# A change to a kernel

A Trainium2 kernel in raw Bass. Each change is traced through the code before it is run; then its result is given, and at the end why.

## The inputs

From the reference program:

~~~python
kernel_name = 'mk_flamingo_gated_d1_seqx_r8_ec2f2a'
~~~

The reference program's inputs, by name, type and shape:

~~~text
x: float32 [32, 56, 512]
ctx_4096: float32 [32, 1500, 512]
mask_SxS2_bk0: bool [56, 1500]
g_xattn: float32 [1]
g_ffn: float32 [1]
L0_xattn_w_q: float32 [512, 512]
L0_xattn_w_k: float32 [128, 512]
L0_xattn_w_v: float32 [128, 512]
L0_xattn_w_out: float32 [512, 512]
L0_ffn_gate_w: float32 [513, 3]
L0_ffn_gate_b: float32 [3]
L0_ffn_w1: float32 [3, 512, 512]
L0_ffn_b1: float32 [3, 512]
L0_ffn_w2: float32 [3, 512, 512]
L0_ffn_b2: float32 [3, 512]
~~~

## The kernel

This version passes the check below. Parts that the changes do not touch are left out, as marked.

~~~python
from contextlib import ExitStack
import concourse.bass as bass
from concourse import mybir
ALU = mybir.AluOpType
ACT = mybir.ActivationFunctionType
AX = mybir.AxisListType
F32 = mybir.dt.float32
BF16 = mybir.dt.bfloat16
I32 = mybir.dt.int32
U8 = mybir.dt.uint8
F16 = mybir.dt.float16
U32 = mybir.dt.uint32
P = 128
WIN = 32
S = P // WIN
LN_EPS = 1e-5
BIG = 1e30
# ... lines 18 to 21 left out
PLAN = (
# ... lines 23 to 32 left out
LEAD_PLAN = (
# ... lines 34 to 36 left out
BANK = {item: bank for item, bank, _ in PLAN + LEAD_PLAN}
def flamingo_block(nc, x, ctx_rows, mask, g_attn, g_ffn, wq, wk, wv, wo, gate_w, gate_r, gate_b, w1, b1, w2, b2, out):
    TOK, DM = x.shape
    NBATCH, KEYS, _ = ctx_rows.shape
    NQ = TOK // NBATCH
    U = 2 * NQ
    DUOS = TOK // (2 * U)
    NB = NBATCH // DUOS
    KC = DM // P
# ... lines 46 to 51 stand in the diff
    LAST = KEYS - WIN
    assert NB == 4 and S * J == NG and HP * J * P == 512
    def present(duo_kind, D):
        return {"lead": ("next",), "first": ("this", "next", "prep"), "mid": ("this", "next", "prev"),
                "last": ("this", "prev"), "tail": ("prev",)}[D].count(duo_kind) > 0
    def in_turn(turn, bank, before=None):
        n = 0
        for item, b, kind in (LEAD_PLAN if turn == "lead" else PLAN):
# ... lines 60 to 64 left out
        def __init__(self, kind, D, second=False):
            self.kind, self.D, self.second = kind, D, second
            self.this, self.next, self.prev = (present(k, kind) for k in ("this", "next", "prev"))
        def before(self, item, bank=None):
# ... lines 69 to 90 left out
    WINDOWS = KEYS // WIN
    OVERLAP = (WINDOWS + 1) * WIN - KEYS
# ... lines 93 to 96 left out
    with ExitStack() as stack:
        def sb(name, shape, dt=F32):
            return stack.enter_context(nc.sbuf_tensor(name, shape, dt))
        def sem(name):
            return stack.enter_context(nc.semaphore(name))
        bank = [stack.enter_context(nc.psum_tensor(f"bank{i}", [P, 512], F32)) for i in range(8)]
        WQ, WO, W1, W2 = 0, KC, KC + HG, KC + HG + NE * KC
# ... lines 104 to 108 left out
        b1_sb = sb("b1_sb", [P, NE, KC])
# ... lines 110 to 113 left out
        N_Q, N_O, N_W1, N_ACT, N_W2, NORMS = 0, 2, 3, 3 + NE, 3 + 2 * NE, 3 + 3 * NE
# ... lines 115 to 117 left out
        scale = sb("scale", [P, NORMS])
        unscale = sb("unscale", [P, NORMS])
        un_q = sb("un_q", [P, 2])
        un_up = sb("un_up", [P, NE + 1])
        un_down = sb("un_down", [P, NE])
        un_o = sb("un_o", [P, 1])
        ones = sb("ones", [P, P])
        gr_sb = sb("gr_sb", [U, NE])
        gb_sb = sb("gb_sb", [U, NE])
        gains = sb("gains", [U, 2])
# ... lines 128 to 133 stand in the diff
        vision_sel = sb("vision_sel", [U, 2, NQ])
        first_sel = sb("first_sel", [U, 2, NQ])
        minus_half = sb("minus_half", [P, NORMS])
        eps_col = sb("eps_col", [U, 2])
# ... lines 138 to 151 stand in the diff
        VB = sb("VB", [P, NB, J, OC])
        x_sb = sb("x_sb", [U, 2, DM])
        ln1_st = sb("ln1_st", [U, 2, 6])
        ln1_mv = sb("ln1_mv", [U, 2, 2])
# ... lines 156 to 162 stand in the diff
        O_sb = sb("O_sb", [U, NB, HP * J, OC])
        O_rec = sb("O_rec", [U, NB, HP * J, S])
        On = sb("On", [U, NB, HP * J, S, DH])
        on_junk = sb("on_junk", [U, 2, DM], BF16)
        on_sq = sb("on_sq", [U, 2])
        on_all = sb("on_all", [P, 2])
# ... lines 169 to 171 left out
        OT = sb("OT", [P, 2, 2, HG, 2, NQ], F16)
# ... lines 173 to 192 left out
        coef = sb("coef", [U, 2, NE])
        coef_down = sb("coef_down", [U, 2, NE])
        b2_part = sb("b2_part", [U, 2, DM])
        b2_sum = sb("b2_sum", [U, 2, DM])
        y = sb("y", [U, 2, DM])
        g_ctx = sb("g_ctx", [P, DM])
# ... lines 199 to 211 stand in the diff
        w1_loaded = sem("w1_loaded")
        norms_summed = sem("norms_summed")
        norm_step = sem("norm_step")
        norms_ready = sem("norms_ready")
        roots_ready = sem("roots_ready")
# ... lines 217 to 228 left out
        consts_ready = sem("consts_ready")
# ... lines 230 to 235 left out
        alive_ready = sem("alive_ready")
        bias_ready = sem("bias_ready")
# ... lines 238 to 250 left out
        on_ready = sem("on_ready")
        on_squared = sem("on_squared")
# ... lines 253 to 275 left out
        g_pe = sem("g_pe")
# ... lines 277 to 281 left out
        def full(eng, turn, item):
            eng.wait_ge(bank_full[BANK[item]], turn.before(item) + 1)
            return bank_free[BANK[item]]
        def taken(eng, turn, item):
            eng.wait_ge(bank_free[BANK[item]], turn.before(item) + 1)
# ... lines 287 to 292 stand in the diff
        def carried(eng):
            eng.sem_inc(waits_carried, 1)
        def general(eng, flag, D, body):
            with eng.If(flag > 0):
                with eng.Fori(0, WINDOWS) as c:
                    body(D * (WINDOWS + 1) + c, c * WIN, False)
# ... lines 299 to 307 stand in the diff
            start = sp.value_load(verdict_i[0:1, 0:1], min_val=0, max_val=LAST)
            flag = sp.value_load(verdict_i[0:1, 1:2], min_val=0, max_val=1)
            def load_context(N):
                for b in range(NB):
                    sp.dma_start(ctx_sb[WIN * b:WIN * (b + 1), :], ctx_v[N, b, bass.ds(start, WIN), :]).then_inc(ctx_loaded, 16)
            def body(turn, ahead=True):
                D = turn.D
                if turn.this:
                    if turn.kind != "first":
                        sp.wait_ge(ln2_stats, 2 * D)
                        carried(sp)
                    sp.dma_start(xr[:], x_v[D]).then_inc(xr_loaded, 16)
                if turn.kind == "first":
                    sp.dma_start(w_slots[:, W1 + 2:W2 + 2, :], w1).then_inc(w1_loaded, 16)
                    sp.dma_start(w_slots[:, W2 + 2:CHUNKS + 2, :], w2).then_inc(w2_loaded, 16)
                if ahead:
                    sp.wait_ge(ctx_read, D + 2)
                    carried(sp)
                    load_context(D + 2)
                    sp.wait_ge(xn_ready, 2 * (D + 2))
                    carried(sp)
                    sp.dma_start(x_sb[:], x_v[D + 2]).then_inc(x_loaded, 16)
                if turn.this:
                    def window(n, first_key, last):
                        sp.wait_ge(g_pe, n * G_PE + 1)
                        carried(sp)
                        for b in range(NB):
                            sp.dma_start(g_ctx[WIN * b:WIN * (b + 1), :],
                                         ctx_v[D, b, bass.ds(first_key, WIN), :]).then_inc(g_loaded, 16)
                    general(sp, flag, D, window)
                if turn.prev:
                    sp.wait_ge(y_ready, 2 * D)
                    carried(sp)
                    sp.dma_start(out_v[D - 1], y[:]).then_inc(y_stored, 16)
            sp.sem_inc(y_stored, 1)
            load_context(0)
            sp.dma_start(w_slots[:, WO + 2:W1 + 2, :], wo).then_inc(wo_loaded, 16)
# ... lines 345 to 351 left out
            sp.wait_ge(y_stored, 16 * DUOS + 1)
        @block.gpsimd
        def _(pool):
            steps = [0]
            g = nc.gpsimd
            def norm_one(N):
                pool.wait_ge(ln1_mean, 2 * N + 2)
                g.tensor_tensor(ln1_r[:, 0, :], ln1_mv[:, :, 1], eps_col[:], ALU.add).then_inc(ln1_step, 1)
# ... lines 360 to 362 left out
                g.tensor_tensor(ln1_r[:, 2, :], ln1_r[:, 1, :], alive[:].broadcast_to([U, 2]), ALU.mult).then_inc(ln1_rstd, 1)
# ... lines 364 to 366 left out
            def lead_norm():
                pool.wait_ge(alive_ready, 1)
                norm_one(0)
                roots(0, N_Q, N_O)
            def made(ins):
                steps[0] += 1
                ins.then_inc(setup_pool, 1)
                pool.wait_ge(setup_pool, steps[0])
            def keep(t, op, fill, base, pattern, mult):
                made(g.affine_select(out=t, in_=t, compare_op=op, fill=fill, base=base, pattern=pattern,
                                     channel_multiplier=mult))
            g.memset(minus_half[:], -0.5)
# ... lines 379 to 385 stand in the diff
            lead_norm()
            g.memset(group_sel[:], 1.0)
            g.memset(s_sel[:], 1.0)
# ... lines 389 to 395 stand in the diff
            keep(s_sel[:], ALU.is_ge, 0.0, 0, [[-WIN, S]], 1)
            keep(s_sel[:], ALU.is_ge, 0.0, WIN - 1, [[WIN, S]], -1)
            keep(text_sel[:], ALU.is_ge, 0.0, -VIS, [[-NQ, 2], [0, NQ]], 1)
            keep(text_sel[:], ALU.is_ge, 0.0, NQ - 1, [[NQ, 2], [0, NQ]], -1)
            keep(vision_sel[:], ALU.is_ge, 0.0, 0, [[-NQ, 2], [0, NQ]], 1)
            keep(vision_sel[:], ALU.is_ge, 0.0, VIS - 1, [[NQ, 2], [0, NQ]], -1)
            keep(first_sel[:], ALU.not_equal, 1.0, 0, [[-NQ, 2], [0, NQ]], 1)
            for values in (g_VB, VB):
                last = g.tensor_copy(values[:, :, :, S * DH:].rearrange("p b j s -> p (b j) s"),
                                     s_sel[:].unsqueeze(1).broadcast_to([P, NB * J, S]))
            last.then_inc(consts_ready, 1)
            def body(turn):
                D = turn.D
                def finish(u):
                    taken(pool, turn, f"dn{NE * u + NE - 1}")
                    g.tensor_tensor(y[:, u, :], y[:, u, :], b2_sum[:, u, :], ALU.add).then_inc(y_ready, 1)
                if turn.next and turn.kind != "lead":
                    norm_one(D + 1)
                if turn.this:
                    for u in range(2):
# ... lines 416 to 420 left out
                        last.then_inc(on_ready, 1)
# ... lines 422 to 425 left out
                if turn.prev:
                    pool.wait_ge(coef_ready, D)
                    for u in range(2):
                        for e in range(NE):
                            n = 10 * (D - 1) + 5 * u + 2 * e
                            g.tensor_tensor((b2_part if e else b2_sum)[:, u, :], b2_sb[:, e, :],
                                            coef[:, u, e:e + 1].broadcast_to([U, DM]), ALU.mult).then_inc(b2_step, 1)
                            if e == 0:
                                pool.wait_ge(b2_step, n + 1)
                            else:
                                pool.wait_ge(b2_step, n)
                                g.tensor_tensor(b2_sum[:, u, :], b2_sum[:, u, :], b2_part[:, u, :], ALU.add).then_inc(b2_step, 1)
                                pool.wait_ge(b2_step, n + 1)
                    finish(0)
                if turn.this:
                    for u in range(2):
                        pool.wait_ge(ln2_mean, 2 * D + u + 1)
                        g.tensor_tensor(ln2_r[:, u, 0:1], ln2_mv[:, u, 1:2], eps_col[:, 0:1], ALU.add).then_inc(ln2_step, 1)
# ... lines 444 to 451 left out
        def _(sca):
            a = nc.scalar
            sca.dma_start(gw_sb[:], gate_w).then_inc(gate_loaded, 16)
            for dst, src in ((b1_sb[:], b1), (gr_sb[:], gate_r.broadcast_to([U, NE])),
# ... lines 456 to 458 left out
                sca.dma_start(dst, src).then_inc(small_loaded, 16)
            squared = [0]
            def square_sum(col, src):
                n = src.free_size()
                if squared[0]:
                    sca.wait_ge(norms_summed, squared[0])
                a.activation(squares[:, 0:n], src, ACT.Square, accum_out=sq[:, col:col + 1]).then_inc(norms_summed, 1)
                squared[0] += 1
            def slots(c0, n):
                return w_slots[:, c0 + 2:c0 + 2 + n, :].rearrange("p c n -> p (c n)")
            def round_weights(c0, c1, n):
                sca.wait_ge(scales_ready, n)
                for c in range(c0, c1):
                    if c >= 2:
                        sca.wait_ge(w_lo, c - 1)
                    a.activation(w_split[:, c, 0, :], w_slots[:, c + 2, :], ACT.Copy,
                                 scale=scale_of(c)).then_inc(w_hi, 1)
            sca.wait_ge(gate_loaded, 16)
            square_sum(N_Q + 1, gw_sb[:])
            sca.wait_ge(wq_loaded, 16)
            square_sum(N_Q, slots(WQ, KC))
            round_weights(WQ, WO, 1)
            def body(turn):
                D = turn.D
                def exps(b):
                    taken(sca, turn, f"S{b}")
                    a.activation(probs[:, b], probs[:, b], ACT.Exp).then_inc(probs_ready, 1)
                def up(i, func, bias, unscale):
                    full(sca, turn, f"up{i}")
                    if i >= 2:
                        sca.wait_ge(act_ready, 6 * (D - 1) + i - 1)
                    for m in range(2):
                        k = 2 * (i % 2) + m
                        ins = a.activation(act_t[:, i % 2, m, :], bank[BANK[f"up{i}"]][:, m * 2 * U:(m + 1) * 2 * U], func,
                                           bias=bias[:, k:k + 1], scale=unscale)
                    return ins
                def round_act(i, src):
                    e, half = divmod(i, 2)
                    a.activation(act[:, 0, e, 2 * half:2 * half + 2, :].rearrange("p m t -> p (m t)"),
                                 src[:, i % 2].rearrange("p m t -> p (m t)"), ACT.Copy,
                                 scale=scale[:, N_ACT + e:N_ACT + e + 1]).then_inc(act_hi, 1)
                def turned_x():
                    for u in range(2):
# ... lines 502 to 513 stand in the diff
                    a.activation(tanh_g[:], gains[:], ACT.Tanh).then_inc(gains_ready, 1)
                    a.activation(b1_half[:], b1_sb[:, 2, :], ACT.Copy, scale=0.5).then_inc(gains_ready, 1)
                    sca.wait_ge(verdict_ready, 1)
                    flags.append(sca.value_load(verdict_i[0:1, 1:2], min_val=0, max_val=1))
                if turn.next:
# ... lines 519 to 524 stand in the diff
                        full(sca, turn, f"hT{u}")
                        a.activation(hT[:, 0, :, u, :], bank[BANK[f"hT{u}"]][:, 0:KC * U].rearrange("p (k t) -> p k t", k=KC),
                                     ACT.Copy, scale=LN_SCALE).then_inc(hT_hi, 1)
                if turn.this:
                    exps(0)
                    exps(1)
                if turn.prev:
                    for i in (0, 1):
                        up(i, ACT.Tanh, b1_sb[:, 0, :], un_up[:, 0:1]).then_inc(bank_free[BANK[f"up{i}"]], 1)
# ... lines 534 to 551 stand in the diff
                if turn.second:
                    round_weights(W2, W2 + KC, 3)
                if turn.this:
                    def window(n, first_key, last):
                        sca.wait_ge(g_pe, n * G_PE + 2)
                        a.activation(g_ctxT[:].rearrange("p k n -> p (k n)"), bank[0][:], ACT.Copy).then_inc(g_act, 1)
                        for b in range(NB):
                            sca.wait_ge(g_dve, n * G_DVE + 3 + 6 * b + 5)
# ... lines 560 to 562 left out
                if turn.prev:
                    for i in (2, 3):
                        up(i, ACT.Gelu, b1_sb[:, 1, :], un_up[:, 1:2]).then_inc(bank_free[BANK[f"up{i}"]], 1)
# ... lines 566 to 568 left out
                if turn.second:
                    round_weights(W2 + KC, W2 + 2 * KC, 3)
                if turn.next and turn.kind != "lead":
                    turned_x()
                if turn.second:
                    round_weights(W2 + 2 * KC, CHUNKS, 3)
# ... lines 575 to 590 stand in the diff
                if turn.this:
                    sca.wait_ge(on_scaled, D + 1)
                    for u in range(2):
                        full(sca, turn, f"OT{u}")
                        for b in range(2):
                            last = a.activation(OT[:, 0, u, :, b, :],
                                                bank[BANK[f"OT{u}"]][:, b * HG * NQ:(b + 1) * HG * NQ].rearrange("p (c q) -> p c q", c=HG),
                                                ACT.Copy, scale=on_scale[:, u:u + 1])
                        last.then_inc(OT_hi, 1)
                if turn.kind == "first":
                    round_weights(W1, W1 + KC, 2)
                    sca.wait_ge(w2_loaded, 16)
                    for e in range(NE):
                        square_sum(N_W2 + e, slots(W2 + e * KC, KC))
                if turn.this:
                    for u in range(2):
                        sca.wait_ge(h_ready, 2 * D + u + 1)
                        a.activation(h_abs[:, u, :], h[:, u, :], ACT.Abs, accum_out=h_sum[:, u:u + 1]).then_inc(h_summed, 1)
# ... lines 609 to 613 left out
        def _(dve):
# ... lines 615 to 617 left out
            def step(ins):
                steps[0] += 1
                ins.then_inc(mask_step, 1)
                dve.wait_ge(mask_step, steps[0])
            def norm_stats(u, src, st, mv, stats, mean, n):
                v.bn_stats(st[:, u, :], src[:, u, :]).then_inc(stats, 1)
# ... lines 624 to 627 left out
            def nstep(ins):
                norm_steps[0] += 1
                ins.then_inc(norm_step, 1)
# ... lines 631 to 636 left out
            def split_weights(c0, c1):
                for c in range(c0, c1):
                    dve.wait_ge(w_hi, c + 1)
                    v.scalar_tensor_tensor(w_split[:, c, 1, :], w_slots[:, c + 2, :], scale_of(c),
                                           w_split[:, c, 0, :], ALU.mult, ALU.subtract).then_inc(w_lo, 1)
            def normalise(N):
                dve.wait_ge(ln1_rstd, N + 1)
                for u in range(2):
                    v.tensor_scalar(xn[:, u, :], x_sb[:, u, :], ln1_mv[:, u, 0:1], ln1_r[:, 2, u:u + 1],
# ... lines 646 to 663 stand in the diff
            dve.sem_inc(norms_ready, 1)
            step(v.tensor_reduce(ends[:, 1:2], seen_at, AX.X, ALU.max))
            v.tensor_scalar(ends[:, 0:1], ends[:, 0:1], -1.0, None, ALU.mult)
            v.memset(verdict[:], 0.0).then_inc(ends_ready, 1)
            scales(0, N_Q, N_O)
            v.tensor_scalar(un_q[:, 0:1], unscale[:, N_Q:N_Q + 1], DH ** -0.5 / LN_SCALE, None, ALU.mult)
            v.tensor_scalar(un_q[:, 1:2], unscale[:, N_Q + 1:N_Q + 2], 1.0 / LN_SCALE, None, ALU.mult).then_inc(scales_ready, 1)
# ... lines 671 to 674 left out
            step(v.tensor_scalar(verdict[:, 4:5], verdict[:, 3:4], float(LAST), None, ALU.min))
            step(v.tensor_tensor(verdict[:, 5:6], verdict[:, 0:1], verdict[:, 1:2], ALU.add))
            step(v.tensor_scalar(verdict[:, 5:6], verdict[:, 5:6], float(-KEYS - WIN), None, ALU.add))
            step(v.tensor_scalar(verdict[:, 6:7], verdict[:, 2:3], 1.0, None, ALU.add))
            step(v.tensor_tensor(verdict[:, 5:6], verdict[:, 5:6], verdict[:, 6:7], ALU.max))
            step(v.tensor_scalar(verdict[:, 5:6], verdict[:, 5:6], 0.0, None, ALU.is_gt))
# ... lines 681 to 688 stand in the diff
                    free = full(dve, turn, f"xT{u}")
                    dve.wait_ge(xT_hi, 2 * (turn.D + 1) + u + 1)
                    v.scalar_tensor_tensor(xnT[:, 1, :, u, :], bank[BANK[f"xT{u}"]][:, 0:KC * U].rearrange("p (k t) -> p k t", k=KC),
                                           LN_SCALE, xnT[:, 0, :, u, :], ALU.mult, ALU.subtract).then_inc(free, 1)
            turned_x(lead)
# ... lines 694 to 704 stand in the diff
                    for s in range(S):
                        last = v.tensor_copy(dst[WIN * s:WIN * (s + 1), b, :, DH * s:DH * (s + 1)],
                                             src[WIN * b:WIN * (b + 1), :, s, :])
                return last
            def body(turn):
                D = turn.D
                def scores(b):
                    src = bank[b][0:U, :].rearrange("p (t k) -> p t k", k=WIN)
                    free = full(dve, turn, f"S{b}")
                    v.tensor_reduce(top[:, b, :], src, AX.X, ALU.max).then_inc(top_ready, 1)
                    dve.wait_ge(top_ready, NB * D + b + 1)
                    v.tensor_tensor(probs[:, b], src, top[:, b, :].unsqueeze(2).broadcast_to([U, HP * J * S, WIN]),
                                    ALU.subtract).then_inc(free, 1)
                def take_probs(b):
                    free = full(dve, turn, f"PT{b}")
                    v.tensor_copy(PT[:, b].rearrange("p t q -> p (t q)"), bank[b][:, 0:HP * J * U]).then_inc(free, 1)
                def take_output(b):
                    free = full(dve, turn, f"O{b}")
                    v.tensor_copy(O_sb[:, b].rearrange("p t c -> p (t c)"), bank[b][0:U, 0:HP * J * OC]).then_inc(free, 1)
                def down(i):
                    u, e = divmod(i, NE)
                    free = full(dve, turn, f"dn{i}")
                    if e:
                        taken(dve, turn, f"dn{i - 1}")
                    v.scalar_tensor_tensor(y[:, u, :], bank[BANK[f"dn{i}"]][0:U, :], coef_down[:, u, e:e + 1],
                                           (y if e else x1)[:, u, :],
                                           ALU.mult, ALU.add).then_inc(free, 1)
                def next_keys():
                    free = full(dve, turn, "K")
                    spread_keys(KB, bank[BANK["K"]]).then_inc(free, 1)
                def next_values():
                    free = full(dve, turn, "V")
                    spread_values(VB, bank[BANK["V"]]).then_inc(free, 1)
                def split_act(i, src):
# ... lines 739 to 741 left out
                    v.scalar_tensor_tensor(lo, src[:, i % 2].rearrange("p m t -> p (m t)"), scale[:, N_ACT + e:N_ACT + e + 1],
                                           hi, ALU.mult, ALU.subtract).then_inc(act_ready, 1)
                if turn.kind == "lead":
                    nstep(v.tensor_scalar(gw_split[:, 0, :], gw_sb[:], scale[:, N_Q + 1:N_Q + 2], None, ALU.mult))
                    v.scalar_tensor_tensor(gw_split[:, 1, :], gw_sb[:], scale[:, N_Q + 1:N_Q + 2], gw_split[:, 0, :],
                                           ALU.mult, ALU.subtract).then_inc(gate_weights, 1)
                    dve.wait_ge(consts_ready, 1)
# ... lines 749 to 756 left out
                def gstep(ins):
                    gate_steps[0] += 1
                    ins.then_inc(gate_step, 1)
# ... lines 760 to 763 left out
                if turn.prev:
                    for u in range(2):
                        free = full(dve, turn, f"hT{u}")
                        dve.wait_ge(hT_hi, 2 * (D - 1) + u + 1)
                        v.scalar_tensor_tensor(hT[:, 1, :, u, :],
                                               bank[BANK[f"hT{u}"]][:, 0:KC * U].rearrange("p (k t) -> p k t", k=KC),
                                               LN_SCALE, hT[:, 0, :, u, :], ALU.mult, ALU.subtract).then_inc(free, 1)
# ... lines 771 to 773 left out
                if turn.prev:
                    free = full(dve, turn, "gate")
                    src = bank[BANK["gate"]]
# ... lines 777 to 781 left out
                    v.scalar_tensor_tensor(sc[:], src[0:U, 0:2 * NE].rearrange("p (u e) -> p u e", u=2), un_q[0:U, 1:2],
                                           sc[:], ALU.mult, ALU.add).then_inc(free, 1)
# ... lines 784 to 786 left out
                    v.tensor_tensor(sc[:], sc[:], gt[:, 3, :].unsqueeze(2).broadcast_to([U, 2, NE]),
                                    ALU.subtract).then_inc(logits_ready, 1)
# ... lines 789 to 810 left out
                if turn.this:
# ... lines 812 to 816 left out
                    def window(n, first_key, last):
                        k = [0]
                        def gdo(ins, wait=True):
                            k[0] += 1
                            ins.then_inc(g_dve, 1)
# ... lines 822 to 832 stand in the diff
                        gdo(spread_values(g_VB, bank[2]))
                        for b in range(NB):
                            src = bank[3][0:U, :].rearrange("p (t k) -> p t k", k=WIN)
                            dve.wait_ge(g_pe, n * G_PE + 4 + 3 * b + 1)
                            gdo(v.tensor_reduce(g_new[:], src, AX.X, ALU.max))
                            gdo(v.tensor_tensor(g_new[:], g_new[:], g_top[:, b, :], ALU.max))
# ... lines 839 to 842 left out
                            dve.wait_ge(g_pe, n * G_PE + 4 + 3 * b + 2)
# ... lines 844 to 849 left out
                            v.tensor_tensor(O_sb[:, b, :, S * DH:], O_sb[:, b, :, S * DH:],
                                            g_decay[:].rearrange("p (t s) -> p t s", s=S), ALU.mult).then_inc(g_scaled, 1)
                            dve.wait_ge(g_scaled, n * NB + b + 1)
                            dve.wait_ge(g_pe, n * G_PE + 4 + 3 * b + 3)
# ... lines 854 to 865 left out
                    for u in range(2):
                        v.reciprocal(O_rec[:, 2 * u:2 * u + 2].rearrange("p b t s -> p (b t) s"),
                                     O_sb[:, 2 * u:2 * u + 2, :, S * DH:].rearrange("p b t s -> p (b t) s")).then_inc(sums_inverted, 1)
# ... lines 869 to 877 left out
                if turn.prev:
# ... lines 879 to 902 left out
                    for i in (4, 5):
                        dve.wait_ge(silu_tanh, 2 * (D - 1) + i - 3)
                        for m in range(2):
                            k = 2 * (i - 4) + m
                            ins = v.tensor_scalar(silu_u[:, i % 2, m, :], bank[BANK[f"up{i}"]][:, m * 2 * U:(m + 1) * 2 * U],
                                                  un_up[:, NE:NE + 1], b1_half[:, k:k + 1], ALU.mult, ALU.add)
                        ins.then_inc(bank_free[BANK[f"up{i}"]], 1)
                        taken(dve, turn, f"up{i}")
                        v.scalar_tensor_tensor(silu_u[:, i % 2], act_t[:, i % 2], 1.0, silu_u[:, i % 2],
                                               ALU.add, ALU.mult).then_inc(acted, 1)
                if turn.kind == "first":
                    free = full(dve, turn, "norms_up")
                    src = bank[BANK["norms_up"]]
# ... lines 916 to 933 left out
                if turn.prev:
                    free = full(dve, turn, "rank")
                    v.tensor_tensor(coef2[:], bank[BANK["rank"]][0:U, 0:4 * NE].rearrange("p (u r e) -> p u r e", u=2, r=2),
                                    best[:].unsqueeze(3).broadcast_to([U, 2, 2, NE]), ALU.mult).then_inc(free, 1)
                    taken(dve, turn, "rank")
                    v.tensor_tensor(coef[:], coef2[:, :, 0, :], coef2[:, :, 1, :], ALU.add).then_inc(coef_ready, 1)
# ... lines 940 to 945 left out
                if turn.this:
                    free = full(dve, turn, "on_norm")
                    v.tensor_scalar(on_all[:], bank[BANK["on_norm"]][:, 0:2], TINY, None, ALU.max).then_inc(free, 1)
# ... lines 949 to 961 left out
                if turn.this:
                    for u in range(2):
                        free = full(dve, turn, f"OT{u}")
# ... lines 965 to 970 left out
                        last.then_inc(free, 1)
# ... lines 972 to 976 left out
                if turn.this:
                    dve.wait_ge(xr_loaded, 16 * (D + 1))
                    for u in range(2):
                        free = full(dve, turn, f"W{u}")
                        v.scalar_tensor_tensor(x1[:, u, :], bank[BANK[f"W{u}"]][0:U, :], un_on[0:U, u:u + 1], xr[:, u, :],
                                               ALU.mult, ALU.add).then_inc(free, 1)
# ... lines 983 to 986 left out
                if turn.this:
                    for u in range(2):
                        dve.wait_ge(ln2_rstd, 2 * D + u + 1)
                        v.tensor_scalar(h[:, u, :], x1[:, u, :], ln2_mv[:, u, 0:1], ln2_r[:, u, 1:2],
                                        ALU.subtract, ALU.mult).then_inc(h_ready, 1)
                if turn.kind == "first":
                    free = full(dve, turn, "norms_down")
                    v.tensor_scalar(sq_all[:, N_W2:NORMS], bank[BANK["norms_down"]][:, 0:NE], TINY, None,
                                    ALU.max).then_inc(free, 1)
# ... lines 996 to 998 left out
                    v.tensor_tensor(un_down[:], unscale[:, N_W2:NORMS], unscale[:, N_ACT:N_W2], ALU.mult).then_inc(scales_ready, 1)
                    split_weights(W1 + KC, W1 + 2 * KC)
                assert gate_steps[0] == GATE_STEPS * turn.prev
            GATE_STEPS = 20
            over_turns(dve, body)
        @block.tensor
        def _(pe):
            t = nc.tensor
# ... lines 1007 to 1012 stand in the diff
                pe.wait_ge(ends_ready, 1)
                for e in range(3):
                    last = t.transpose(bank[7][0:1, e * NQ:(e + 1) * NQ], ends[:, e:e + 1], ident[0:NQ, 0:NQ])
                last.then_inc(ends_turned, 1)
            def transposes(dst, src, rows):
# ... lines 1018 to 1021 left out
                for i, (left, right) in enumerate(pairs):
                    last = t.matmul(dst, left, right, start=i == 0, stop=i == len(pairs) - 1)
                return last
            def split_chain(dst, pairs):
                for i, (left, right) in enumerate(pairs):
                    t.matmul(dst, left(0), right(0), start=i == 0, stop=False)
# ... lines 1028 to 1042 stand in the diff
                    last = t.transpose(dst[:, i * U:(i + 1) * U],
                                       probs[:, b, S * i:S * (i + 1), :].rearrange("p s k -> p (s k)"), ident[0:U, 0:U])
                return last
            def output_item(dst, values, b):
                for i in range(HP * J):
                    last = t.matmul(dst[0:U, i * OC:(i + 1) * OC], PT[:, b, i, :], values[:, b, i % J, :], start=True, stop=True)
# ... lines 1049 to 1057 left out
            def body(turn):
                D = turn.D
                def item(name):
                    at = turn.before(name)
                    if not (isinstance(at, int) and at == 0):
                        pe.wait_ge(bank_free[BANK[name]], at)
                    return bank[BANK[name]]
# ... lines 1065 to 1071 stand in the diff
                    done(f"PT{b}", probs_item(dst, b))
                def do_output(b):
                    done(f"O{b}", output_item(item(f"O{b}"), VB, b))
                def do_up(i):
                    dst = item(f"up{i}")
                    e, half = divmod(i, 2)
                    if half == 0:
                        pe.wait_ge(w_lo, W1 + (e + 1) * KC)
# ... lines 1080 to 1116 left out
                def turn_context():
                    dst = item("ctxT")
                    pe.wait_ge(ctx_loaded, 16 * NB * (D + 2))
# ... lines 1120 to 1128 left out
                if turn.kind == "lead":
# ... lines 1130 to 1141 left out
                    pe.wait_ge(consts_ready, 1)
                    pe.wait_ge(bias_ready, 1)
# ... lines 1144 to 1146 left out
                if turn.this:
                    for name in ("Q0", "K", "V") + (() if turn.next else ("Q1",)):
                        pe.wait_ge(bank_free[BANK[name]], turn.before(None, BANK[name]))
# ... lines 1150 to 1188 left out
                if turn.this:
                    do_output(2)
                    do_output(3)
                    def window(n, first_key, last):
                        pe.wait_ge(g_loaded, 16 * NB * (n + 1))
                        pe.wait_ge(g_dve, n * G_DVE + 1)
                        transposes(bank[0], g_ctx, P).then_inc(g_pe, 1)
                        pe.wait_ge(g_act, n * G_ACT + 1)
                        key_item(bank[1], g_ctxT).then_inc(g_pe, 1)
# ... lines 1198 to 1204 stand in the diff
                            output_item(bank[1], g_VB, b).then_inc(g_pe, 1)
                    with pe.If(flags[0] > 0):
                        for b in range(NB):
                            taken(pe, turn, f"O{b}")
                        carried(pe)
# ... lines 1210 to 1230 left out
                if turn.this:
                    dst = item("on_norm")
                    pe.wait_ge(on_squared, 2 * D + 2)
# ... lines 1234 to 1237 left out
                if turn.this:
                    for u in range(2):
                        dst = item(f"OT{u}")
                        pe.wait_ge(on_ready, 2 * D + u + 1)
# ... lines 1242 to 1251 left out
                if turn.this:
                    if turn.kind == "first":
                        pe.wait_ge(w_lo, W1)
# ... lines 1255 to 1266 left out
def kernel(**inputs):
# ... lines 1268 to 1273 left out
    B, NQ, DM = x.shape
    NG, HG, DH = 8, 4, 16
    KC = DM // P
# ... lines 1277 to 1303 left out
~~~

## The check

Each version is built for the chip and then run in the instruction-level simulator with its race detector on. The run must end, and the outputs must be finite and agree with the reference within bounds. A version can fail by a data race, a semaphore race, a deadlock, NaN or inf, wrong values, a read of memory that it has not written, or a refusal by the build. The simulator fills memory that was never written with NaN and refuses most reads of bytes that still belong to an earlier tile. The race detector takes semaphore waits and drains, with what follows from them, as order. Queue order serves between TensorE's matmuls and transposes, except in the row-tile case below; on another engine it does not order a compute instruction's write after an earlier compute instruction's read, whatever the distance. It also counts as data races, when nothing orders them, two engines on one PSUM bank and 32-partition quadrant, reads included; two matmuls from different row tiles of one tiling mode into one bank and quadrant; and two Pool instructions in which different Q7 cores both read or both write the same 16 partitions, the cores being counted from each operand's start partition. A wait on an engine's compute instruction covers its earlier compute instructions. Most reads of SBUF or PSUM bytes last written under another tensor's name are refused, padding included.

## Change 1, to the kernel above

~~~diff
--- before.py
+++ after.py
@@ -46,6 +46,7 @@
     NG, DH, HG = 8, 16, 4
     J = NG // S
     HP = HG // 2
+    HALF = P // J
     OC = S * DH + S
     NE = 3
     VIS = int(NQ * 0.3)
@@ -128,6 +129,7 @@
         tanh_g = sb("tanh_g", [U, 2])
         ident = sb("ident", [P, P])
         pair_ident = sb("pair_ident", [NQ, U], BF16)
+        half_ident = sb("half_ident", [NQ, J, HALF], BF16)
         group_sel = sb("group_sel", [P, NG])
         s_sel = sb("s_sel", [P, S])
         text_sel = sb("text_sel", [U, 2, NQ])
@@ -138,14 +140,14 @@
         early = w_slots[:, W2 + 2:CHUNKS + 2, :].rearrange("p c n -> p (c n)")
         key_up = early[0:NQ, 0:KEYS]
         seen_at = early[0:NQ, KEYS:2 * KEYS]
-        mask_sb = sb("mask_sb", [NQ, KEYS], U8)
+        mask_sb = sb("mask_sb", [HALF + NQ, KEYS], U8)
         ends = sb("ends", [NQ, 3])
         row_any = sb("row_any", [NQ, 1])
         row_any_bf = sb("row_any_bf", [NQ, 1], BF16)
         alive = sb("alive", [U, 1])
         verdict = sb("verdict", [1, 8])
         verdict_i = sb("verdict_i", [1, 2], I32)
-        bias_win = sb("bias_win", [NQ, WIN], BF16)
+        row_any_halves = sb("row_any_halves", [P, 1])
         ctx_sb = sb("ctx_sb", [P, DM])
         ctxT_sb = sb("ctxT_sb", [P, KC, P])
         KB = sb("KB", [P, NB, NG, WIN])
@@ -156,7 +158,7 @@
         ln1_r = sb("ln1_r", [U, 3, 2])
         xn = sb("xn", [U, 2, DM])
         xnT = sb("xnT", [P, 2, KC, 2, U], F16)
-        QT = sb("QT", [P, NB, HG, NQ])
+        QT = sb("QT", [P, NB, J, HG, NQ])
         top = sb("top", [U, NB, HP * J * S])
         probs = sb("probs", [U, NB, HP * J * S, WIN])
         PT = sb("PT", [P, NB, HP * J, U])
@@ -199,13 +201,13 @@
         g_ctxT = sb("g_ctxT", [P, KC, P])
         g_KB = sb("g_KB", [P, NB, NG, WIN])
         g_VB = sb("g_VB", [P, NB, J, OC])
-        g_bias = sb("g_bias", [NQ, WIN], BF16)
         g_top = sb("g_top", [U, NB, HP * J * S])
         g_new = sb("g_new", [U, HP * J * S])
         g_decay = sb("g_decay", [U, HP * J * S])
         bank_full = [sem(f"bank_full{i}") for i in range(8)]
         bank_free = [sem(f"bank_free{i}") for i in range(8)]
         mask_loaded = sem("mask_loaded")
+        mask_again = sem("mask_again")
         wkv_loaded = sem("wkv_loaded")
         wq_loaded = sem("wq_loaded")
         wo_loaded = sem("wo_loaded")
@@ -287,6 +289,10 @@
         def scale_of(c):
             col = N_Q if c < WO else N_O if c < W1 else (N_W1 if c < W2 else N_W2) + (c - W1) // KC % NE
             return scale[:, col:col + 1]
+        def own(j):
+            return slice(HALF * j, HALF * (j + 1))
+        def other(j):
+            return slice(HALF * (1 - j), HALF * (1 - j) + NQ)
         G_PE = 3 + 3 * NB
         G_ACT = 1 + 2 * NB
         G_DVE = 3 + 6 * NB
@@ -299,9 +305,10 @@
                 body(D * (WINDOWS + 1) + WINDOWS, LAST, True)
         @block.sync
         def _(sp):
-            sp.dma_start(mask_sb[:], mask).then_inc(mask_loaded, 16)
+            sp.dma_start(mask_sb[0:NQ, :], mask).then_inc(mask_loaded, 16)
             sp.dma_start(x_sb[:], x_v[0]).then_inc(x_loaded, 16)
             sp.dma_start(w_slots[:, WQ + 2:WO + 2, :], wq).then_inc(wq_loaded, 16)
+            sp.dma_start(mask_sb[HALF:HALF + NQ, :], mask).then_inc(mask_again, 16)
             sp.dma_start(wk_sb[:], wk).then_inc(wkv_loaded, 16)
             sp.dma_start(wv_sb[:], wv).then_inc(wkv_loaded, 16)
             sp.wait_ge(verdict_ready, 1)
@@ -379,7 +386,10 @@
             g.memset(eps_col[:], LN_EPS)
             g.memset(ident[:], 0.0)
             g.memset(ones[:], 1.0)
+            g.memset(half_ident[:], 0.0)
             made(g.memset(pair_ident[:], 0.0))
+            g.affine_select(out=half_ident[:], in_=half_ident[:], compare_op=ALU.not_equal, fill=1.0, base=0,
+                            pattern=[[0, J], [-1, HALF]], channel_multiplier=1)
             keep(pair_ident[:].rearrange("p (a q) -> p a q", a=2), ALU.not_equal, 1.0, 0, [[0, 2], [-1, NQ]], 1)
             made(g.iota(key_up, [[1, KEYS]], base=1, channel_multiplier=0, allow_small_or_imprecise_dtypes=True))
             keep(ident[:], ALU.not_equal, 1.0, 0, [[-1, P]], 1)
@@ -389,7 +399,8 @@
             g.memset(text_sel[:], 1.0 / ((NQ - VIS) * DM))
             g.memset(vision_sel[:], 1.0 / (VIS * DM))
             g.memset(first_sel[:], 0.0)
-            g.memset(g_VB[:], 0.0)
+            for t in (QT, KB, g_KB, g_VB):
+                g.memset(t[:], 0.0)
             made(g.memset(VB[:], 0.0))
             keep(group_sel[:], ALU.is_ge, 0.0, 0, [[-DH, NG]], 1)
             keep(group_sel[:], ALU.is_ge, 0.0, DH - 1, [[DH, NG]], -1)
@@ -502,12 +513,19 @@
                         full(sca, turn, f"xT{u}")
                         a.activation(xnT[:, 0, :, u, :], bank[BANK[f"xT{u}"]][:, 0:KC * U].rearrange("p (k t) -> p k t", k=KC),
                                      ACT.Copy, scale=LN_SCALE).then_inc(xT_hi, 1)
+                def on_squares():
+                    for u in range(2):
+                        sca.wait_ge(on_ready, 2 * D + u + 1)
+                        a.activation(on_junk[:, u, :], On[:, 2 * u:2 * u + 2].rearrange("p b t s d -> p (b t s d)"),
+                                     ACT.Square, accum_out=on_sq[:, u:u + 1]).then_inc(on_squared, 1)
                 def queries():
                     for i in range(2):
                         free = full(sca, turn, f"Q{i}")
-                        a.activation(QT[:, :, 2 * i:2 * i + 2, :].rearrange("p b c q -> p c b q"),
-                                     bank[BANK[f"Q{i}"]][:, 0:4 * U].rearrange("p (c b q) -> p c b q", c=2, b=NB),
-                                     ACT.Copy, scale=un_q[:, 0:1]).then_inc(free, 1)
+                        for j in range(J):
+                            last = a.activation(QT[own(j), :, j, 2 * i:2 * i + 2, :].rearrange("p b c q -> p c b q"),
+                                                bank[BANK[f"Q{i}"]][own(j), 0:4 * U].rearrange("p (c b q) -> p c b q", c=2, b=NB),
+                                                ACT.Copy, scale=un_q[own(j), 0:1])
+                        last.then_inc(free, 1)
                 if turn.kind == "lead":
                     turned_x()
                     sca.wait_ge(small_loaded, 16 * 6)
@@ -519,6 +537,11 @@
                     free = full(sca, turn, "ctxT")
                     a.activation(ctxT_sb[:].rearrange("p k n -> p (k n)"), bank[BANK["ctxT"]][:], ACT.Copy).then_inc(free, 1)
                 if turn.kind == "lead":
+                    sca.wait_ge(consts_ready, 1)
+                    for j in range(J):
+                        r = other(j)
+                        a.activation(QT[r, :, j, :, :], ident[r, r].unsqueeze(1).unsqueeze(1).broadcast_to([NQ, NB, HG, NQ]),
+                                     ACT.Copy)
                     queries()
                 if turn.prev:
                     for u in range(2):
@@ -534,18 +557,19 @@
                     for i in (0, 1):
                         taken(sca, turn, f"up{i}")
                         round_act(i, act_t)
+                if turn.this:
+                    exps(2)
+                    exps(3)
                 if turn.second:
                     round_weights(W1 + 2 * KC, W2, 2)
-                if turn.this:
-                    exps(2)
-                    exps(3)
                 if turn.kind == "first":
                     sca.wait_ge(wo_loaded, 16)
                     square_sum(N_O, slots(WO, HG))
                     sca.wait_ge(w1_loaded, 16)
                     for e in range(NE):
+                        square_sum(N_ACT + e, b1_sb[:, e, :])
+                    for e in range(NE - 1):
                         square_sum(N_W1 + e, slots(W1 + e * KC, KC))
-                        square_sum(N_ACT + e, b1_sb[:, e, :])
                 if turn.prev:
                     sca.wait_ge(logits_ready, D)
                     a.activation(sc[:], sc[:], ACT.Exp).then_inc(gate_exp, 1)
@@ -575,16 +599,15 @@
                 if turn.prev:
                     for i in (4, 5):
                         up(i, ACT.Tanh, b1_half, un_up[:, NE:NE + 1]).then_inc(silu_tanh, 1)
-                if turn.this:
-                    for u in range(2):
-                        sca.wait_ge(on_ready, 2 * D + u + 1)
-                        a.activation(on_junk[:, u, :], On[:, 2 * u:2 * u + 2].rearrange("p b t s d -> p (b t s d)"),
-                                     ACT.Square, accum_out=on_sq[:, u:u + 1]).then_inc(on_squared, 1)
+                if turn.this and turn.kind != "first":
+                    on_squares()
                 if turn.prev:
                     for i in (4, 5):
                         sca.wait_ge(acted, 2 * (D - 1) + i - 3)
                         round_act(i, silu_u)
                 if turn.kind == "first":
+                    square_sum(N_W1 + NE - 1, slots(W1 + (NE - 1) * KC, KC))
+                    on_squares()
                     round_weights(WO, W1, 2)
                 if turn.next and turn.kind != "lead":
                     queries()
@@ -646,18 +669,19 @@
                                     ALU.subtract, ALU.mult).then_inc(xn_ready, 1)
             lead = Turn("lead", -1)
             dve.wait_ge(mask_loaded, 16)
-            step(v.tensor_reduce(row_any[:], mask_sb[:], AX.X, ALU.max))
+            step(v.tensor_reduce(row_any[:], mask_sb[0:NQ, :], AX.X, ALU.max))
             v.tensor_copy(row_any_bf[:], row_any[:]).then_inc(row_any_ready, 1)
             v.tensor_scalar(ends[:, 2:3], row_any[:], -1.0, None, ALU.mult)
             dve.wait_ge(x_loaded, 16)
             for u in range(2):
                 norm_stats(u, x_sb, ln1_st, ln1_mv, ln1_stats, ln1_mean, u + 1)
             dve.wait_ge(alive_turned, 1)
+            v.tensor_copy(row_any_halves[:], bank[5][:, 1:2])
             v.tensor_copy(alive[:], bank[5][0:U, 0:1]).then_inc(alive_ready, 1)
             dve.wait_ge(setup_pool, 3)
-            step(v.scalar_tensor_tensor(seen_at, key_up, float(-KEYS - 1), mask_sb[:], ALU.add, ALU.mult))
+            step(v.scalar_tensor_tensor(seen_at, key_up, float(-KEYS - 1), mask_sb[0:NQ, :], ALU.add, ALU.mult))
             step(v.tensor_reduce(ends[:, 0:1], seen_at, AX.X, ALU.min))
-            step(v.tensor_tensor(seen_at, mask_sb[:], key_up, ALU.mult))
+            step(v.tensor_tensor(seen_at, mask_sb[0:NQ, :], key_up, ALU.mult))
             free = full(dve, lead, "norms_q")
             v.tensor_scalar(sq_all[:, N_Q:N_O], bank[BANK["norms_q"]][:, 0:2], TINY, None, ALU.max).then_inc(free, 1)
             taken(dve, lead, "norms_q")
@@ -681,8 +705,12 @@
             v.tensor_copy(verdict_i[:, 0:1], verdict[:, 4:5])
             v.tensor_copy(verdict_i[:, 1:2], verdict[:, 5:6]).then_inc(verdict_ready, 1)
             def take_bias(dst, first_key):
-                return v.tensor_scalar(dst[:], mask_sb[:, bass.ds(first_key, WIN)], row_any[:, 0:1], BIG,
-                                       ALU.subtract, ALU.mult)
+                for j in range(J):
+                    r = other(j)
+                    last = v.tensor_scalar(dst[r, :, S * j:S * (j + 1), :],
+                                           mask_sb[r, bass.ds(first_key, WIN)].unsqueeze(1).unsqueeze(1)
+                                           .broadcast_to([NQ, NB, S, WIN]), row_any_halves[r, 0:1], BIG, ALU.subtract, ALU.mult)
+                return last
             split_weights(WQ, WO)
             def turned_x(turn):
                 for u in range(2):
@@ -694,11 +722,19 @@
             dve.wait_ge(verdict_ready, 1)
             start = dve.value_load(verdict_i[0:1, 0:1], min_val=0, max_val=LAST)
             flag = dve.value_load(verdict_i[0:1, 1:2], min_val=0, max_val=1)
-            take_bias(bias_win, start).then_inc(bias_ready, 1)
+            dve.wait_ge(alive_ready, 1)
+            dve.wait_ge(mask_again, 16)
+            dve.wait_ge(consts_ready, 1)
+            take_bias(KB, start).then_inc(bias_ready, 1)
             def spread_keys(dst, src):
-                return v.tensor_tensor(dst[:], src[:, 0:P].rearrange("p (b k) -> p b k", b=NB).unsqueeze(2)
-                                       .broadcast_to([P, NB, NG, WIN]),
-                                       group_sel[:].unsqueeze(1).unsqueeze(3).broadcast_to([P, NB, NG, WIN]), ALU.mult)
+                for j in range(J):
+                    r = own(j)
+                    last = v.tensor_tensor(dst[r, :, S * j:S * (j + 1), :],
+                                           src[r, 0:P].rearrange("p (b k) -> p b k", b=NB).unsqueeze(2)
+                                           .broadcast_to([HALF, NB, S, WIN]),
+                                           group_sel[r, S * j:S * (j + 1)].unsqueeze(1).unsqueeze(3)
+                                           .broadcast_to([HALF, NB, S, WIN]), ALU.mult)
+                return last
             def spread_values(dst, src):
                 src = src[:, 0:P].rearrange("p (j s d) -> p j s d", j=J, s=S)
                 for b in range(NB):
@@ -822,11 +858,13 @@
                             if wait:
                                 dve.wait_ge(g_dve, n * G_DVE + k[0] + 1)
                         if last:
-                            take_bias(g_bias, first_key).then_inc(bias_ready, 1)
+                            take_bias(g_KB, first_key).then_inc(bias_ready, 1)
                             dve.wait_ge(bias_ready, D + 2)
-                            gdo(v.memset(g_bias[:, 0:OVERLAP], -BIG))
+                            for j in range(J):
+                                ins = v.memset(g_KB[other(j), :, S * j:S * (j + 1), 0:OVERLAP], -BIG)
+                            gdo(ins)
                         else:
-                            gdo(take_bias(g_bias, first_key))
+                            gdo(take_bias(g_KB, first_key))
                         dve.wait_ge(g_pe, n * G_PE + 3)
                         gdo(spread_keys(g_KB, bank[1]))
                         dve.wait_ge(g_pe, n * G_PE + 4)
@@ -1007,6 +1045,7 @@
             pe.sem_inc(g_pe, 1)
             pe.wait_ge(setup_pool, 2)
             pe.wait_ge(row_any_ready, 1)
+            t.matmul(bank[5][:, 1:2], half_ident[:].rearrange("p j q -> p (j q)"), row_any_bf[:], start=True, stop=True)
             t.matmul(bank[5][0:U, 0:1], pair_ident[:], row_any_bf[:], start=True, stop=True).then_inc(alive_turned, 1)
             pe.wait_ge(setup_pool, 4)
             def find_window():
@@ -1028,15 +1067,12 @@
                     t.matmul(dst, left(0), right(1), start=False, stop=False)
                     last = t.matmul(dst, left(1), right(0), start=False, stop=i == len(pairs) - 1)
                 return last
-            def score_item(dst, bias, keys, b):
-                t.matmul(dst[0:U, :].rearrange("p (t k) -> p t k", k=WIN), pair_ident[:],
-                         bias[:].unsqueeze(1).broadcast_to([NQ, HP * J * S, WIN]), start=True, stop=False,
-                         skip_group_check=True)
+            def score_item(dst, keys, b):
                 for hp in range(HP):
                     for j in range(J):
                         c = (hp * J + j) * P
-                        last = t.matmul(dst[0:U, c:c + P], QT[:, b, 2 * hp:2 * hp + 2, :].rearrange("p c q -> p (c q)"),
-                                        keys[:, b, S * j:S * (j + 1), :], start=False, stop=True, skip_group_check=True)
+                        last = t.matmul(dst[0:U, c:c + P], QT[:, b, j, 2 * hp:2 * hp + 2, :].rearrange("p c q -> p (c q)"),
+                                        keys[:, b, S * j:S * (j + 1), :], start=True, stop=True)
                 return last
             def probs_item(dst, b):
                 for i in range(HP * J):
@@ -1065,7 +1101,7 @@
                 def done(name, ins):
                     ins.then_inc(bank_full[BANK[name]], 1)
                 def do_scores(b):
-                    done(f"S{b}", score_item(item(f"S{b}"), bias_win, KB, b))
+                    done(f"S{b}", score_item(item(f"S{b}"), KB, b))
                 def do_probs(b):
                     dst = item(f"PT{b}")
                     pe.wait_ge(probs_ready, NB * D + b + 1)
@@ -1198,7 +1234,7 @@
                         value_item(bank[2], g_ctxT).then_inc(g_pe, 1)
                         pe.wait_ge(g_dve, n * G_DVE + 3)
                         for b in range(NB):
-                            score_item(bank[3], g_bias, g_KB, b).then_inc(g_pe, 1)
+                            score_item(bank[3], g_KB, b).then_inc(g_pe, 1)
                             pe.wait_ge(g_act, n * G_ACT + 1 + 2 * b + 2)
                             probs_item(bank[0], b).then_inc(g_pe, 1)
                             pe.wait_ge(g_dve, n * G_DVE + 4 + 6 * b + 5)
~~~

### Trace

**Step 1. The hunks.**
- `HALF = P // J`: P=128, S=4, NG=8, so J=2 and HALF=64.
- New tile `half_ident` [NQ, 2, 64] BF16.
- `mask_sb` grows to HALF+NQ rows; `bias_win` goes; `row_any_halves` [128, 1] comes.
- `QT` gains a J axis.
- `g_bias` goes; semaphore `mask_again` comes.
- Helpers `own(j)` and `other(j)`.
- SP: mask DMA into rows 0:NQ, and a second into rows 64:64+NQ.
- Pool: memset and `affine_select` of `half_ident`; memsets of `QT`, `KB`, `g_KB`, `g_VB`.
- Activation: `on_squares` helper, `queries` split by j, identity blocks in `QT`, `exps(2)`/`exps(3)` moved before a `round_weights`, squares reordered.
- DVE: row-sliced mask reads, copy of bank 5 column 1, new `take_bias`, `spread_keys`, window bias and memsets.
- PE: extra matmul into bank 5, and `score_item` without the bias matmul.

**Step 2. The score algebra.** For j=0, `own` is rows 0:64 and `other` is 64:64+NQ; for j=1, `own` is 64:128 and `other` is 0:NQ. Do the 128 contraction rows give QK plus bias? `group_sel` is one on row r for group r//16, so rows 0:64 carry groups 0..3 and rows 64:128 carry 4..7. These are exactly the groups `S*j:S*(j+1)`. The matmul for j reads `QT[:, b, j, ...]`: own rows hold queries, and other row q holds `ident[r, r]`, one at column q. `KB[other(j), b, S*j.., k]` holds the bias of query q. The sum is QK plus bias for each c. If NQ<64, the leftover rows are zero in both operands from the memsets. The value holds.

**Step 3. Does a later duo erase the bias?** `spread_keys` writes `dst[own(j), :, S*j:S*(j+1), :]`, while the bias for j sits at `other(j)` in the same columns. For j=0 that is rows 0:64 against 64:64+NQ, with groups 0..3; for j=1 the rows swap, with groups 4..7. They are disjoint. `queries` likewise writes only `QT[own(j), :, j]`, so the identity survives the first, middle and last duo.

**Step 4. half_ident.** The memset is followed by `made(g.memset(pair_ident[:], 0.0))`, whose wait at 1 covers it before `affine_select`. That select has no increment, but the next `keep` raises `setup_pool` to 2, and PE waits for 2 before reading; a wait on a later Pool instruction covers the earlier one. The numbers 3 (iota) and 4 (ident) are undisturbed, since the select is not `made`. The predicate is p-q≠0, so [p, j, q] is one where p=q. Output row 64j+q equals `row_any[q]`, and zero for q≥NQ.

**Step 5. Bank 5.** Matmul one writes column 1 on 128 partitions with start; matmul two writes column 0 with start. Does the second start lose column 1? The Trainium skill's PSUM page says such a matmul clears written bits, not data, and nothing accumulates later. Both start at row 0 with K=NQ, so the row tile is the same. `alive_turned` sits on the second and covers the first. DVE copies column 1 before the `alive` copy, so `alive_ready` covers both reads; the next owner of bank 5 stands on left-out lines, but any order it had after the `alive` copy includes the new one.

**Step 6. take_bias.** Its operands are `mask_sb[r]`, `row_any_halves[r, 0:1]` and `dst[r]`, all starting at partition 64 or all at 0, so the quadrants agree. The free shape is [NB=4, S=4, WIN=32], equal on both sides. Rows 64 up come under `mask_again`, waited at 16 from a single DMA issued before SP's `verdict_ready` wait. Rows 0:NQ come under `mask_loaded`. `row_any_halves` is covered by `dve.wait_ge(alive_ready, 1)`. The Pool memset of `KB` precedes `consts_ready`, which DVE waits for. The values are (1-1)·BIG=0, (0-1)·BIG=-1e30, or 0 for an empty row, as before and without bf16 rounding.

**Step 7. The new consts_ready waits: a cycle?** Pool reaches `consts_ready` after `lead_norm`, which needs `alive_ready` and DVE's norm work, both ahead of the new DVE wait. The rest is memsets, `keep`s and copies waiting on Pool itself. Activation waits after `turned_x` and the ctxT copy; its gate and wq squares, which feed the norms, are earlier. No printed arrow returns.

**Step 8. Identity in QT and queries.** Activation reads `ident` after `consts_ready`, and the `QT` memset precedes the same signal. Source [NQ, NB, HG, NQ] equals `QT[r, :, j, :, :]`, with three free dimensions, like the old `queries` pattern. The identity write precedes `queries`; PE waits `bank_free` of Q0 before scores, and that covers it. Each Q bank is released on the j=1 instruction, after both reads. The scale `un_q[own(j)]` starts where its data does.

**Step 9. score_item.** Four matmuls write columns 0, 128, 256 and 384, each start and stop true, so all 512 columns are written and DVE's whole-bank read has data. Later starts clear bits only. Adding -1e30 to QK in fp32 stays finite.

**Step 10. General windows.** Before window n+1's `take_bias` on `g_KB`, has PE finished reading? DVE waited `g_pe` at `n * G_PE + 4 + 9 + 3` for the last output, which follows every score matmul. In the last window, `bias_ready` on j=1 and the wait at D+2 order both bias writes before the two memsets. The memsets cover `other(j)`, columns 0:OVERLAP. `gdo(ins)` counts one, so the bias/keys/values total is still three and PE's wait at +3 holds.

**Step 11. Squares moved in "first".** The old list made norms 4 to 9 before the gate section; the new one makes 4 to 8, then the ninth before `on_squares`. The total before `norms_up` remains 9. Is the raw chunk intact? `w_split` has the same chunk size as `w_slots`, and the `w_lo` throttle fits it lying over the slots. The chunk range W1+2KC.. =16..19 lies in slots 18..21; rounding by then has reached chunk 3. That is intact. Could PE wait for nine while Activation waits for PE? Between the two places Activation needs the windows and xT. DVE takes `norms_up` after its window and before `on_norm`, and the ninth square precedes `on_squares`. PE's own place for `norms_up` against xT is on left-out lines, so no printed cycle exists.

**Step 12. exps(2), exps(3) before round_weights in "second".** `exps` needs `bank_free` of S2 and S3 from DVE's `scores`. A cycle would need DVE to split those weights before `scores(2)`; those lines are left out. Printed code shows none.

**Step 13. Space.** At NQ≤64, `QT` grows by at most 4 KiB, `half_ident` adds 256 bytes, and two 64-byte biases go. The total cannot be formed.

**Step 14. Weighing.** No printed line yields a fault. The riskiest new access is PE reading the bias rows of `KB` and the identity rows of `QT`; `pe.wait_ge(bias_ready, 1)` and the `bank_free` wait on Q0 close it. The residual risk is the two reorderings against unseen PE and DVE order. The forecast is a pass.

Verdict before the run: it passes the check (chance of passing: 77 in 100).

### Result

The version passed the check.

## Why change 1 passed

A near version failed with a data race:

~~~text
RaceCondition: Serialization hazard (Pool instruction with Q7 core 4 reading SBUF partitions 64-79 then Pool instruction with Q7 core 0 reading SBUF partitions 64-79): the earlier instruction is Pool instruction #40 and engine Pool is only synchronized with Pool instructions through #38 when the current instruction issues; two Q7 cores both reading, or both writing, the same 16 SBUF partitions at the same time can corrupt data and hang the Pool engine (seen on trn2 hardware). Make the Pool engine wait for the earlier instruction's completion before it issues the current one.
Earlier instruction:
[cut]
~~~

From that version to this one:

~~~diff
--- before.py
+++ after.py
@@ -415,8 +415,4 @@
                 last = g.tensor_copy(values[:, :, :, S * DH:].rearrange("p b j s -> p (b j) s"),
                                      s_sel[:].unsqueeze(1).broadcast_to([P, NB * J, S]))
-            for j in range(J):
-                r = other(j)
-                last = g.tensor_copy(QT[r, :, j, :, :].rearrange("p b c q -> p b c q"),
-                                     ident[r, r].unsqueeze(1).unsqueeze(1).broadcast_to([NQ, NB, HG, NQ]))
             last.then_inc(consts_ready, 1)
             def body(turn):
@@ -543,4 +539,8 @@
                 if turn.kind == "lead":
                     sca.wait_ge(consts_ready, 1)
+                    for j in range(J):
+                        r = other(j)
+                        a.activation(QT[r, :, j, :, :], ident[r, r].unsqueeze(1).unsqueeze(1).broadcast_to([NQ, NB, HG, NQ]),
+                                     ACT.Copy)
                     queries()
                 if turn.prev:
~~~

The new queries need an identity block in `QT[r, :, j, :, :]` at `other(j)`, and `other(0)` starts at partition 64. In the passing version the Activation engine writes it, after `sca.wait_ge(consts_ready, 1)`, so the `QT` memset and `ident` are finished. PE reads `QT` only after the `bank_free` increments that follow in `queries()`.

The near version did the same copy on Pool, right after the two `g.tensor_copy` of `s_sel`. The message names Q7 core 4 and then core 0 both reading partitions 64-79. Cores are counted from the operand's start. The `s_sel` copy starts at 0, so its partitions 64-79 belong to core 4. A copy from `ident[r, r]` with r starting at 64 gives them to core 0. Instruction #40 is likely the `s_sel` copy into `VB`; no wait stood between it and the identity copy. The rule comes from the message and from the text of the check, which counts the cores from each operand's start partition.

Removing the loop leaves Pool no printed operand that starts away from partition 0; the new `half_ident` select also starts at 0.

The bias survives later duos because `spread_keys` writes only `own(j)` rows of the groups whose bias lies in `other(j)`.

On a chip. No chip run of this version is shown, and a pass in the simulator leaves that open.

The trace in hindsight. Steps 2, 3, 6 and 8 decided the case: the algebra, the disjoint halves, the mask and bias waits, and Activation's wait on `consts_ready`. Recounted: 4 + 9 + 3 = 16 in step 10 and chunks 16 to 19 in slots 18 to 21 in step 11 agree with the code. The trace did not test Pool operands' start partitions, which is the risk the near version met. Steps 5, 11 and 12 rest partly on left-out lines: the next owner of bank 5, the `w_split` layout, PE's place for `norms_up`, and the split order. The pass settles these doubts for the simulator, and also that the memory fits.

To carry over. When a change adds copies whose operands start at partition 64, check which engine issues them: on Pool the Q7 cores are counted from that start, so a neighbouring instruction that starts at 0 and also reads, or also writes, the same partitions needs a completed wait or an explicit drain in between.
